# A change to a kernel

A Trainium2 kernel in raw Bass. Each change is traced through the code before it is run; then its result is given, and at the end why.

## The inputs

The reference program's inputs, by name, type and shape:

~~~text
x: float32 [12500, 128]
src: int32 [212500]
dst: int32 [212500]
edge_type_16: int32 [212500]
L0_gnn_weight: float32 [8, 128, 128]
L0_gnn_w_comp: float32 [16, 8]
L0_gnn_h_bias: float32 [128]
L1_gnn_W_neigh: float32 [128, 128]
L1_gnn_W_self: float32 [128, 128]
L1_gnn_b_self: float32 [128]
~~~

## The kernel

This version passes the check below. Parts that the changes do not touch are left out, as marked.

~~~python
import concourse.bass as bass
from concourse import mybir
# ... lines 3 to 8 stand in the diff
DVE_ONLY = [mybir.EngineType.DVE]
P = 128
WIN = 16
CPG = 8
UNROLL = 8
SLOTS = 8
AHEAD = 4
# ... lines 16 to 18 left out
LAG = 3
FAR = 65536.0
EPS = 1e-5
def gnn_kernel(nc, x_in, src, dst, etype, weight, w_comp, h_bias, w_neigh, w_self, b_self, x1_rows, out):
    n_nodes, d = x_in.shape
    (n_edges,) = src.shape
    n_bases = weight.shape[0]
    n_rels = w_comp.shape[0]
    assert d == P and n_rels * CPG == P and weight.shape[1] == d and weight.shape[2] == d
    group_edges = CPG * P
    full_chunks = n_edges // P
    rest_edges = n_edges - full_chunks * P
    etiles = -(-n_edges // (P * P))
    chunks = etiles * P
    groups = chunks // CPG
    bodies = groups // UNROLL
    last_tile_chunks = full_chunks - (etiles - 1) * P
    assert 0 < last_tile_chunks < P and rest_edges > 0 and groups % UNROLL == 0
    last_group = groups - 1
    last_group_chunks = full_chunks - last_group * CPG
    assert 0 < last_group_chunks < CPG
# ... lines 40 to 42 left out
    tiles_p = -(-ntiles // UNROLL) * UNROLL
    nodes_p = tiles_p * P
    nbodies = tiles_p // UNROLL
# ... lines 46 to 51 stand in the diff
            return ctx.enter_context(nc.sbuf_tensor(name, shape, dt))
        def pb(name, shape):
            return ctx.enter_context(nc.psum_tensor(name, shape, F32))
        def sem(name):
            return ctx.enter_context(nc.semaphore(name))
        acc = sb("acc", [P, 2, nodes_p])
        xin = sb("xin", [P, 2, TPH, d])
        xout = sb("xout", [P, 2, TPH, d])
        rows = sb("rows", [P, SLOTS, CPG, d])
        idx = sb("idx", [P, SLOTS, CPG], I32)
        src_t = sb("src_t", [P, chunks + SLOTS * CPG], I32)
        rel_t = sb("rel_t", [P, chunks])
        base = sb("base", [1, chunks], I32)
        span = sb("span", [1, 2], I32)
        ident = sb("ident", [P, P])
        onesm = sb("onesm", [P, P])
        lane_i = sb("lane_i", [P, WIN], I32)
# ... lines 69 to 71 left out
        rel_of_p = sb("rel_of_p", [P, 1])
        wc_blk = sb("wc_blk", [P, CPG, n_bases])
        bias_col = sb("bias_col", [P, 1])
        bself = sb("bself", [1, d])
        wn = sb("wn", [P, d])
        ws = sb("ws", [P, d])
        stage = sb("stage", [P, TPH, P])
        xt = sb("xt", [P, TPH, P])
        rdeg = sb("rdeg", [P, QUAD])
        stats = sb("stats", [P, 2, TPH, 6])
        mv = sb("mv", [P, TPH, 2])
        std = sb("std", [P, TPH])
        rstd = sb("rstd", [P, TPH])
        shift = sb("shift", [P, TPH])
        epst = sb("epst", [P, 1])
        due_i = sb("due_i", [P, etiles], I32)
        due = sb("due", [P, etiles])
        late = sb("late", [P, 2])
# ... lines 90 to 95 stand in the diff
            assert taken[0] <= nodes_p
            return acc[:, 1, taken[0] - words:taken[0]]
        a = first_layer(2 * CPG * n_bases * WIN).rearrange("p (u c b n) -> p u c b n", u=2, c=CPG, b=n_bases)
        sums = first_layer(2 * CPG * n_bases * WIN)
# ... lines 100 to 106 stand in the diff
        work2 = acc[:, 1, 0:chunks].rearrange("p (t e) -> p t e", t=etiles)
        work3 = xt[:, 1, :]
        base0 = first_layer(chunks).bitcast(I32)
        src_i = sums[:, 0:chunks].rearrange("p (t e) -> p t e", t=etiles).bitcast(I32)
        dst_i = halves[:, 0:chunks].rearrange("p (t e) -> p t e", t=etiles).bitcast(I32)
# ... lines 112 to 119 stand in the diff
                  for z in zps]
        lbank = [z[:, 0] for z in zbanks]
        class Sweep:
            def __init__(self, n):
# ... lines 124 to 131 stand in the diff
                self.a_ready = sem(f"a_ready{n}")
                self.z_done = sem(f"z_done{n}")
                self.z_copied = sem(f"z_copied{n}")
# ... lines 135 to 139 left out
        class Norm:
            def __init__(self, n):
# ... lines 142 to 153 left out
                self.added = sem(f"q_added{n}")
# ... lines 155 to 164 left out
        w1 = Sweep("_o1")
        first_in = w1.gathered
# ... lines 167 to 172 left out
        s_pad = sem("s_pad")
        s_ids = sem("s_ids")
        s_w = sem("s_w")
        s_const = sem("s_const")
# ... lines 177 to 182 stand in the diff
        s_relf = sem("s_relf")
        s_lo = sem("s_lo")
        s_tr = sem("s_tr")
        s_trc = sem("s_trc")
        s_rowp = sem("s_rowp")
        quads = [(q, min(TPH, etiles - q)) for q in range(0, etiles, TPH)]
        with nc.Block() as block:
# ... lines 190 to 196 stand in the diff
                    sp.dma_start(tile[0:last_tile_chunks, etiles - 1, :],
                                 dram[(etiles - 1) * P * P:full_chunks * P].rearrange("(p e) -> p e", e=P)).then_inc(s_ids, 16)
                    sp.dma_start(tile[last_tile_chunks:last_tile_chunks + 1, etiles - 1, 0:rest_edges],
# ... lines 200 to 205 stand in the diff
                sp.dma_start(bself[0:1, :], b_self.rearrange("(p o) -> p o", p=1)).then_inc(s_w, 16)
                sp.wait_ge(s_blk0, 1)
                for c in range(CPG):
                    sp.dma_start(wc_blk[c * n_rels:(c + 1) * n_rels, c, :], w_comp).then_inc(s_w, 16)
            @block.gpsimd
            def _(pool):
                nc.gpsimd.iota(lane_i[:, :], pattern=[[1, WIN]], base=0, channel_multiplier=0).then_inc(s_const, 1)
                nc.gpsimd.iota(part_i[:, :], pattern=[[0, 1]], base=0, channel_multiplier=1).then_inc(s_const, 1)
                nc.gpsimd.iota(due_i[:, :], pattern=[[2 * QUAD, etiles]], base=(1 - LAG) * QUAD,
                               channel_multiplier=0).then_inc(s_const, 1)
                nc.gpsimd.memset(ident[:, :], 0.0).then_inc(s_pl, 1)
                pool.wait_ge(s_pl, 1)
                nc.gpsimd.affine_select(out=ident[:, :], in_=ident[:, :], compare_op=ALU.not_equal, fill=1.0, base=0,
                                        pattern=[[-1, P]], channel_multiplier=1).then_inc(s_const, 1)
                nc.gpsimd.memset(wc_blk[:, :, :], 0.0).then_inc(s_blk0, 1)
                nc.gpsimd.memset(src_t[:, chunks:chunks + SLOTS * CPG], 0).then_inc(s_const, 1)
                pool.wait_ge(w1.idx_ready, 1)
                for s in range(AHEAD):
                    for c in range(CPG):
                        pool.indirect_dma_start(
                            out=rows[:, s, c, :], out_offset=None, in_=x_in,
                            in_offset=bass.IndirectOffsetOnAxis(ap=idx[:, s, c:c + 1], axis=0)).then_inc(first_in[s], 16)
            @block.scalar
            def _(act):
                act.wait_ge(s_first, 16)
                nc.scalar.copy(work3, src_i[:, 0, :]).then_inc(s_firstf, 1)
                act.wait_ge(s_firstt, 1)
                nc.scalar.copy(idx[:, :, :].rearrange("p s c -> p (s c)"), tps[0][:, 0, 0:SLOTS * CPG]).then_inc(w1.idx_ready, SLOTS)
                act.wait_ge(s_ids, 96)
                nc.scalar.copy(work0, src_i).then_inc(s_srcf, 1)
                act.wait_ge(s_bias, 16)
                part = nodes_p // len(quads)
                for k, (q, m) in enumerate(quads):
# ... lines 239 to 257 stand in the diff
                dve.wait_ge(s_dl, 3)
                nc.vector.tensor_scalar(late[:, 1:2], late[:, 0:1], float(P // 2), float(QUAD), ALU.is_ge,
# ... lines 260 to 268 left out
                nc.vector.tensor_copy(rel_of_p[:, :], rel_of_p_i[:, :])
# ... lines 270 to 288 left out
                for k, (q, m) in enumerate(quads):
                    dve.wait_ge(s_trr, k + 1)
                    nc.vector.tensor_copy(rel_t[:, q * P:(q + m) * P].rearrange("p (t e) -> p t e", t=m),
                                          tps[1][:, 0:m, :]).then_inc(s_relc, 1)
# ... lines 293 to 301 left out
                nc.vector.tensor_scalar(flags[0:1, 2:3], flags[0:1, 0:1], float(WIN), None, ALU.is_lt).then_inc(s_dl, 1)
                dve.wait_ge(s_dl, 18)
# ... lines 304 to 309 stand in the diff
            def _(pe):
                pe.wait_ge(s_const, 4)
                pe.wait_ge(s_firstf, 1)
                nc.tensor.transpose(tps[0][:, 0, :], work3, ident[:, :]).then_inc(s_firstt, 1)
                pe.wait_ge(w1.idx_ready, SLOTS)
                pe.wait_ge(s_relf, 1)
                pe.wait_ge(s_srcf, 1)
                for k, (q, m) in enumerate(quads):
                    if k:
                        pe.wait_ge(s_relc, k)
                    for j in range(m):
                        last = nc.tensor.transpose(tps[1][:, j, :], work2[:, q + j, :], ident[:, :])
                    last.then_inc(s_trr, 1)
                    if k == 0:
                        for j in range(m):
                            last = nc.tensor.transpose(tps[0][:, j, :], work0[:, q + j, :], ident[:, :])
                        last.then_inc(s_tr, 1)
                pe.wait_ge(s_lo, 2)
                for k, (q, m) in enumerate(quads):
                    if k >= 2:
                        pe.wait_ge(s_relc, len(quads) + k - 1)
                    for j in range(m):
                        last = nc.tensor.matmul(lbank[k % 2][0:1, j, :], lo[:, q + j:q + j + 1], ident[:, :],
                                                start=True, stop=True)
                    last.then_inc(s_rowp, 1)
                pe.wait_ge(s_relc, 2 * len(quads) - 1)
                nc.tensor.matmul(lbank[0][0:1, 0, :], wide, ident[:, :], start=True, stop=True)
                nc.tensor.matmul(lbank[0][0:1, 1, :], late[:, 0:1], ident[:, :], start=True, stop=True).then_inc(s_rowp, 1)
                for k, (q, m) in enumerate(quads):
                    if k:
                        pe.wait_ge(s_trc, k)
                        for j in range(m):
                            last = nc.tensor.transpose(tps[0][:, j, :], work0[:, q + j, :], ident[:, :])
                        last.then_inc(s_tr, 1)
# ... lines 344 to 348 left out
        def gather_groups(pool, w, table, first=0):
# ... lines 350 to 366 left out
        def gather_in_line(pool, w, table, first=0):
            for g in range(first, groups):
                if g >= SLOTS:
                    pool.wait_ge(w.z_done, g - SLOTS + 1 + 2)
                pool.sem_inc(w.turn, 1)
                real = last_group_chunks + 1 if g == last_group else CPG
                for c in range(real):
# ... lines 374 to 377 left out
                    ).then_inc(w.gathered[g % SLOTS], 16 if c < real - 1 else 16 * (CPG - real + 1))
        def forget_gathers(pool, w):
            for s in range(SLOTS):
                pool.wait_ge(w.gathered[s], groups // SLOTS * 16 * CPG)
            pool.dma_reset(range(w.gathered[0].num, w.gathered[-1].num + 1))
        def stage_first_indices(w):
            for s in range(SLOTS):
                nc.scalar.copy(idx[:, s, :], src_t[:, s * CPG:(s + 1) * CPG]).then_inc(w.idx_ready, 1)
        def stage_indices(w, i, u):
            nc.scalar.copy(idx[:, u % SLOTS, :],
                           src_t[:, bass.ds((i * UNROLL + u + SLOTS) * CPG, CPG)]).then_inc(w.idx_ready, 1)
        def rows_in(pe, w, i, u):
            pe.wait_ge(w.gathered[u % SLOTS], (i * (UNROLL // SLOTS) + u // SLOTS + 1) * 16 * CPG)
        def make_onehot(i, u):
            r = rel_t[:, bass.ds((i * UNROLL + u) * CPG, CPG)]
            return nc.vector.tensor_tensor(oh1[:, u % 2], r.unsqueeze(2).to_broadcast([P, CPG, WIN]),
                                           lane[:, :].unsqueeze(1).to_broadcast([P, CPG, WIN]), ALU.is_equal)
        def add_group(dve, w, i, u, ready, kinds):
            _, starts = nc.values_load_multi_w_load_instructions(
                base[0:1, bass.ds((i * UNROLL + u) * CPG, CPG)], engines=DVE_ONLY, min_val=0, max_val=n_nodes,
# ... lines 398 to 400 left out
            for c in range(CPG):
                target = acc[:, 0:kinds, bass.ds(starts[c], WIN)]
                if c:
                    dve.wait_ge(w.rmw, i * (UNROLL * (CPG - 1)) + u * (CPG - 1) + c)
                add = nc.vector.tensor_tensor(target, target, yps[u % 2][:, 0:kinds, c, :], ALU.add)
                add.then_inc(w.rmw if c < CPG - 1 else w.group_added, 1)
        def next_sweep(dve, w):
            nc.vector.tensor_scalar(lane[:, :], lane[:, :], float(WIN), None, ALU.add).then_inc(w.moved, 1)
# ... lines 409 to 445 stand in the diff
            nc.scalar.copy(zsb[:, u % 2], zps[u % 2][:, :, :, :]).then_inc(w.z_copied, 1)
            if indices:
                stage_indices(w, i, u)
        def scale_onehot(dve, w, i, u):
            g = i * UNROLL + u
# ... lines 451 to 459 stand in the diff
            dve.wait_ge(w.onehot, g + 1)
            nc.vector.tensor_tensor(
                a[:, u % 2], oh1[:, u % 2].unsqueeze(2).to_broadcast([P, CPG, n_bases, WIN]),
                wcp[:, h, u % HALF, :].rearrange("p (c b) -> p c b", c=CPG).unsqueeze(3)
                .to_broadcast([P, CPG, n_bases, WIN]), ALU.mult).then_inc(w.a_ready, 1)
        def basis_sums(pe, w, i, u):
            g = i * UNROLL + u
# ... lines 467 to 477 stand in the diff
            for c in range(CPG):
                last = nc.tensor.matmul(zps[u % 2][:, c], rows[:, u % SLOTS, c, :], a[:, u % 2, c],
                                        start=True, stop=True)
            last.then_inc(w.z_done, 1)
        def project(pe, w, i, u):
# ... lines 483 to 485 left out
            for b in range(n_bases):
                last = nc.tensor.matmul(yps[u % 2][:, 0], wb[:, b, :], zsb[:, u % 2, :, b, :],
                                        start=(b == 0), stop=(b == n_bases - 1))
            last.then_inc(w.y_done, 1)
# ... lines 490 to 495 left out
        def plain_sums(pe, w, i, u):
# ... lines 497 to 501 left out
            for c in range(CPG):
                last = nc.tensor.matmul(yps[u % 2][:, 0, c], rows[:, u % SLOTS, c, :], oh1[:, u % 2, c],
                                        start=True, stop=True)
            last.then_inc(w.z_done, 1)
        def load_rows(sp, n, k, table):
            sp.wait_ge(n.added, k + 1)
            sp.dma_start(xin[:, 0], table[bass.ds(k * QUAD, QUAD), :].rearrange("(t p) f -> p t f", p=P)
                         ).then_inc(n.loaded, 16)
# ... lines 510 to 513 left out
        def load_last_rows(sp, n, table, after):
            sp.wait_ge(n.added, after + 2)
            sp.dma_start(xin[:, 0, 0, :], table[last_quad * QUAD:full_ntiles * P, :]).then_inc(n.loaded, 16)
            sp.dma_start(xin[0:rest_nodes, 0, 1, :], table[full_ntiles * P:n_nodes, :]).then_inc(n.loaded, 16)
        def stage_sums(act, n, k, m=TPH):
            act.wait_ge(n.product, k + 1)
            nc.scalar.copy(stage[:, 0:m], acc[:, 0, bass.ds(k * QUAD, m * P)]).then_inc(n.staged, 1)
# ... lines 521 to 530 left out
        def turn_sums(pe, n, k, m=TPH):
            pe.wait_ge(n.added, k + 1)
            pe.wait_ge(n.staged, k + 1)
            for j in range(m):
                last = nc.tensor.transpose(tps[1][:, j, :], stage[:, j, :], ident[:, :])
            last.then_inc(n.product, 1)
        def turn_x1(pe, n, k, loaded, count, s=0, m=TPH):
            pe.wait_ge(n.xt_ready, k + 1)
            pe.wait_ge(loaded, count)
            for j in range(m):
                last = nc.tensor.transpose(tps[0][:, j, :], xin[:, s, j, :], ident[:, :])
            last.then_inc(n.turned, 1)
        def copy_x1t(act, n, k, m=TPH):
            act.wait_ge(n.product, k + 1)
            act.wait_ge(n.turned, k + 1)
            nc.scalar.copy(xt[:, 0:m, :], tps[0][:, 0:m, :]).then_inc(n.xt_ready, 1)
        def both_products(pe, n, k, m=TPH):
            pe.wait_ge(n.added, k + 1)
            pe.wait_ge(n.xt_ready, k + 2)
            pe.wait_ge(n.staged, k + 1)
            for j in range(m):
                nc.tensor.matmul(tps[1][:, j, :], stage[:, j, :], wn[:, :], start=True, stop=False)
                nc.tensor.matmul(tps[1][:, j, :], xt[:, j, :], ws[:, :], start=False, stop=False)
                last = nc.tensor.matmul(tps[1][:, j, :], onesm[0:1, :], bself[0:1, :], start=False, stop=True)
            last.then_inc(n.product, 1)
        def free_rows_out(dve, n, k):
            dve.wait_ge(n.stored, (k + 1) * 16)
        def add_rows(dve, n, k, loaded, count, s=0, m=TPH):
            dve.wait_ge(n.product, k + 2)
            dve.wait_ge(loaded, count)
            nc.vector.tensor_tensor(xout[:, s, 0:m], xin[:, s, 0:m], tps[1][:, 0:m, :], ALU.add).then_inc(n.added, 1)
        def tile_stats(dve, n, k, s=0, m=TPH):
            dve.wait_ge(n.added, k + 2)
            dve.sem_inc(n.step_v, 1)
            for j in range(m):
                last = nc.vector.bn_stats(stats[:, 0, j, :], xout[:, s, j, :])
            last.then_inc(n.bn, 1)
            dve.wait_ge(n.bn, k + 1)
            dve.sem_inc(n.step_v, 1)
            for j in range(m):
                last = nc.vector.bn_aggr(mv[:, j, :], stats[:, 0, j, :])
            last.then_inc(n.stats, 1)
# ... lines 573 to 582 left out
        def normalise(act, n, k, s=0, m=TPH):
            act.wait_ge(n.factors, k + 1)
            act.sem_inc(n.step_a, 1)
            for j in range(m):
                last = nc.scalar.activation(xout[:, s, j, :], xout[:, s, j, :], ACT.Identity, bias=shift[:, j:j + 1],
                                            scale=rstd[:, j:j + 1])
            last.then_inc(n.norm, 1)
        def store_rows(sp, n, k, table):
            sp.wait_ge(n.norm, k + 2)
            sp.dma_start(table[bass.ds(k * QUAD, QUAD), :].rearrange("(t p) f -> p t f", p=P),
                         xout[:, 0]).then_inc(n.stored, 16)
# ... lines 594 to 602 left out
        assert full_ntiles == last_quad * TPH + 1
        w2 = Sweep("_o2")
        n1, n2 = Norm("_o1"), Norm("_o2")
        with nc.If(in_order):
            degrees_zero = sem("degrees_zero")
            last_tiles = ntiles - last_quad * TPH
            late_quad = last_quad - 1
            assert bodies - LAG == late_quad
# ... lines 611 to 628 stand in the diff
                    store_last_rows(sp, n1, x1_rows)
                    sp.wait_ge(n1.stored, (late_quad + 1) * 16)
                    sp.wait_ge(n1.stored_late, 48)
                    load_rows(sp, n2, 0, x1_rows)
                    load_late_rows(sp, n2, x1_rows)
                    with sp.Fori(0, late_quad - 1) as k:
                        load_rows(sp, n2, k + 1, x1_rows)
                        store_rows(sp, n2, k, out)
                    load_last_rows(sp, n2, x1_rows, late_quad - 1)
                    store_rows(sp, n2, late_quad - 1, out)
                    store_late_rows(sp, n2, out)
                    store_last_rows(sp, n2, out)
                    sp.wait_ge(n2.stored, (late_quad + 1) * 16)
                    sp.wait_ge(n2.stored_late, 48)
                @block.gpsimd
                def _(pool):
                    gather_in_line(pool, w1, x_in, first=AHEAD)
                    pool.wait_ge(n1.stored, (late_quad + 1) * 16)
                    pool.wait_ge(n1.stored_late, 48)
                    pool.sem_inc(w1.turn, 1)
                    gather_in_line(pool, w2, x1_rows[0:n_nodes, :])
                @block.scalar
                def _(act):
                    act.sem_inc(w1.z_copied, 2)
                    act.sem_inc(n1.norm, 1)
                    def layer1(i, quads_too, end=False):
                        k = i - LAG
                        for u in range(UNROLL):
# ... lines 657 to 663 left out
                            if u == 0:
                                act.wait_ge(w1.group_added, i * UNROLL + 2)
# ... lines 666 to 670 left out
                            if u == UNROLL - LAST and end:
                                act.wait_ge(w1.group_added, groups - LAST + 2)
# ... lines 673 to 678 left out
                    act.wait_ge(w1.group_added, groups + 2)
# ... lines 680 to 686 left out
                    def layer2(i, quads_too, end=False):
                        k = i - LAG
                        for u in range(UNROLL):
# ... lines 690 to 693 left out
                            if u == 6 and quads_too:
                                normalise(act, n2, k)
                            if u == UNROLL - LAST and end:
                                copy_x1t(act, n2, late_quad)
                            if u == UNROLL - 1 and end:
                                roots(act, n2, late_quad)
                    with act.Fori(0, LAG) as i:
                        layer2(i, False)
                    with act.Fori(LAG, bodies - 1) as i:
                        layer2(i, True)
                    layer2(bodies - 1, True, end=True)
                    normalise(act, n2, late_quad, 1)
                    copy_x1t(act, n2, last_quad, last_tiles)
                    roots(act, n2, last_quad)
                    normalise(act, n2, last_quad, 0, last_tiles)
# ... lines 709 to 714 stand in the diff
                    def zero_quad(k):
                        nc.vector.tensor_copy(acc[:, 0, bass.ds(k * QUAD, QUAD)],
                                              zero[:, 0:1].to_broadcast([P, QUAD])).then_inc(n1.zeroed, 1)
                    def layer1(i, quads_too, end=False):
                        k = i - LAG
                        for u in range(UNROLL):
                            scale_onehot(dve, w1, i, u)
                            if u == UNROLL - LAST + 2 and end:
                                tile_factors(dve, n1, late_quad)
                            if u:
                                add_group(dve, w1, i, u - 1, w1.y_done, 1)
                            if u == 2 and quads_too:
# ... lines 727 to 730 left out
                            if u == 4 and quads_too:
                                tile_factors(dve, n1, k)
                            if u == UNROLL - LAST + 1 and end:
                                add_rows(dve, n1, late_quad, n1.loaded_late, 16, 1)
                                zero_quad(late_quad)
                                tile_stats(dve, n1, late_quad, 1)
                        add_group(dve, w1, i, UNROLL - 1, w1.y_done, 1)
                    dve.sem_inc(n1.start, 1)
                    with dve.Fori(0, LAG) as i:
# ... lines 740 to 743 left out
                    dve.wait_ge(n1.stored, (late_quad + 1) * 16)
# ... lines 745 to 752 left out
                    dve.sem_inc(n2.added, 1)
# ... lines 754 to 775 left out
                    with dve.Fori(0, LAG) as i:
                        layer2(i, False)
                    with dve.Fori(LAG, bodies - 1) as i:
                        layer2(i, True)
                    layer2(bodies - 1, True, end=True)
                    tile_factors(dve, n2, late_quad)
                    dve.wait_ge(w2.group_added, groups + 2)
                    stage_means(dve, n2, last_quad, last_tiles)
                    dve.wait_ge(n2.stored, (late_quad + 1) * 16)
                    add_rows(dve, n2, last_quad, n2.loaded, (late_quad + 2) * 16, 0, last_tiles)
                    tile_stats(dve, n2, last_quad, 0, last_tiles)
                    tile_factors(dve, n2, last_quad)
                @block.tensor
                def _(pe):
                    pe.sem_inc(w1.wc_ready, 2)
# ... lines 791 to 796 stand in the diff
                            project(pe, w1, i, u)
                            if u == 1 and quads_too:
                                turn_sums(pe, n1, i - LAG)
                            if u == UNROLL - LAST and end:
                                turn_sums(pe, n1, late_quad)
                    with pe.Fori(0, LAG) as i:
                        layer1(i, False)
                    with pe.Fori(LAG, bodies - 1) as i:
                        layer1(i, True)
                    layer1(bodies - 1, True, end=True)
                    turn_sums(pe, n1, last_quad, last_tiles)
                    pe.wait_ge(n1.added, last_quad + 2)
                    pe.sem_inc(w2.z_done, 2)
                    pe.sem_inc(n2.product, 1)
                    def layer2(i, quads_too, end=False):
                        k = i - LAG
                        for u in range(UNROLL):
                            plain_sums(pe, w2, i, u)
                            if u == 0 and quads_too:
                                turn_x1(pe, n2, k, n2.loaded, (k + 1) * 16)
                            if u == 3 and quads_too:
# ... lines 818 to 826 left out
                    layer2(bodies - 1, True, end=True)
                    turn_x1(pe, n2, last_quad, n2.loaded, (late_quad + 2) * 16, 0, last_tiles)
                    both_products(pe, n2, last_quad, last_tiles)
        with nc.Else():
# ... lines 831 to 833 left out
            with nc.Block() as block:
                @block.gpsimd
                def _(pool):
                    for s in range(AHEAD):
                        pool.wait_ge(first_in[s], 16 * CPG)
                @block.vector
                def _(dve):
                    nc.vector.tensor_copy(base0[0:1, :], base[0:1, :]).then_inc(base_kept, 1)
                    dve.wait_ge(base_kept, 1)
# ... lines 843 to 855 stand in the diff
                        forget_gathers(pool, w)
                    @block.scalar
                    def _(act):
                        act.sem_inc(w.z_copied, 2)
                        stage_first_indices(w)
                        with act.Fori(0, bodies) as i:
                            for u in range(UNROLL):
                                copy_sums(act, w, i, u)
# ... lines 864 to 869 stand in the diff
                                scale_onehot(dve, w, i, u)
                                if u:
                                    add_group(dve, w, i, u - 1, w.y_done, 1)
                            add_group(dve, w, i, UNROLL - 1, w.y_done, 1)
                        dve.wait_ge(w.group_added, groups + 2)
                        next_sweep(dve, w)
                    @block.tensor
                    def _(pe):
# ... lines 878 to 883 stand in the diff
                                project(pe, w, i, u)
                nc.all_engine_barrier(sems_to_clear=w.all)
            with nc.Block() as block:
                @block.scalar
                def _(act):
                    act.sem_inc(n.norm, 1)
                    with act.Fori(0, last_quad) as k:
                        stage_sums(act, n, k)
                        roots(act, n, k)
                        normalise(act, n, k)
                    stage_sums(act, n, last_quad, last_tiles)
                    roots(act, n, last_quad)
                    normalise(act, n, last_quad, 0, last_tiles)
                @block.tensor
                def _(pe):
                    pe.sem_inc(n.product, 1)
                    with pe.Fori(0, last_quad) as k:
                        turn_sums(pe, n, k)
                    turn_sums(pe, n, last_quad, last_tiles)
                @block.vector
                def _(dve):
                    dve.sem_inc(n.added, 1)
                    dve.sem_inc(n.stored, 16)
                    nc.vector.tensor_copy(base[0:1, :], base0[0:1, :]).then_inc(n.start, 1)
                    nc.vector.tensor_copy(lane[:, :], lane_i[:, :])
                    with dve.Fori(0, last_quad) as k:
                        free_rows_out(dve, n, k)
                        add_rows(dve, n, k, n.loaded, (k + 1) * 16)
                        tile_stats(dve, n, k)
                        tile_factors(dve, n, k)
                    dve.wait_ge(n.stored, (last_quad + 1) * 16)
                    add_rows(dve, n, last_quad, n.loaded, (last_quad + 2) * 16, 0, last_tiles)
                    tile_stats(dve, n, last_quad, 0, last_tiles)
                    tile_factors(dve, n, last_quad)
                @block.gpsimd
                def _(pool):
                    pool.wait_ge(n.start, 1)
                    def zero_both(k):
                        pool.wait_ge(n.product, k + 2)
                        pool.sem_inc(n.step_p, 1)
                        nc.gpsimd.tensor_copy(acc[:, :, bass.ds(k * QUAD, QUAD)],
                                              zero[:, 0:1].unsqueeze(2).to_broadcast([P, 2, QUAD]))
                    with pool.Fori(0, last_quad) as k:
                        zero_both(k)
                    zero_both(last_quad)
                @block.sync
                def _(sp):
                    with sp.Fori(0, last_quad) as k:
                        load_rows(sp, n, k, x_in)
                        store_rows(sp, n, k, x1_rows)
                    load_last_rows(sp, n, x_in, last_quad - 1)
                    store_last_rows(sp, n, x1_rows)
                    sp.wait_ge(n.stored, (last_quad + 1) * 16)
                    sp.wait_ge(n.stored_late, 32)
            nc.all_engine_barrier(sems_to_clear=n.all)
            with nc.Fori(0, span_v + 1, WIN):
                with nc.Block() as block:
                    @block.gpsimd
                    def _(pool):
                        gather_groups(pool, w, x1_rows[0:n_nodes, :])
                        forget_gathers(pool, w)
                    @block.scalar
                    def _(act):
                        stage_first_indices(w)
                        with act.Fori(0, bodies) as i:
                            for u in range(UNROLL):
                                free_slot(act, w, i, u)
                    @block.vector
                    def _(dve):
                        dve.sem_inc(w.group_added, 2)
                        with dve.Fori(0, bodies) as i:
                            for u in range(UNROLL):
                                plain_onehot(dve, w, i, u)
                                if u:
                                    add_group(dve, w, i, u - 1, w.z_done, 2)
                            add_group(dve, w, i, UNROLL - 1, w.z_done, 2)
                        dve.wait_ge(w.group_added, groups + 2)
                        next_sweep(dve, w)
                    @block.tensor
                    def _(pe):
                        pe.sem_inc(w.z_done, 2)
                        with pe.Fori(0, bodies) as i:
                            for u in range(UNROLL):
                                plain_sums(pe, w, i, u)
                nc.all_engine_barrier(sems_to_clear=w.all)
            with nc.Block() as block:
                @block.scalar
                def _(act):
                    act.sem_inc(n.norm, 1)
                    act.sem_inc(n.xt_ready, 1)
                    with act.Fori(0, last_quad) as k:
                        copy_x1t(act, n, k)
                        roots(act, n, k)
                        normalise(act, n, k)
                    copy_x1t(act, n, last_quad, last_tiles)
                    roots(act, n, last_quad)
                    normalise(act, n, last_quad, 0, last_tiles)
                @block.tensor
                def _(pe):
                    pe.sem_inc(n.product, 1)
                    with pe.Fori(0, last_quad) as k:
                        turn_x1(pe, n, k, n.loaded, (k + 1) * 16)
                        both_products(pe, n, k)
                    turn_x1(pe, n, last_quad, n.loaded, (last_quad + 2) * 16, 0, last_tiles)
                    both_products(pe, n, last_quad, last_tiles)
                @block.vector
                def _(dve):
                    dve.sem_inc(n.added, 1)
                    dve.sem_inc(n.stored, 16)
                    with dve.Fori(0, last_quad) as k:
                        stage_means(dve, n, k)
                        free_rows_out(dve, n, k)
                        add_rows(dve, n, k, n.loaded, (k + 1) * 16)
                        tile_stats(dve, n, k)
                        tile_factors(dve, n, k)
                    stage_means(dve, n, last_quad, last_tiles)
                    dve.wait_ge(n.stored, (last_quad + 1) * 16)
                    add_rows(dve, n, last_quad, n.loaded, (last_quad + 2) * 16, 0, last_tiles)
                    tile_stats(dve, n, last_quad, 0, last_tiles)
                    tile_factors(dve, n, last_quad)
                @block.sync
                def _(sp):
                    with sp.Fori(0, last_quad) as k:
                        load_rows(sp, n, k, x1_rows)
                        store_rows(sp, n, k, out)
                    load_last_rows(sp, n, x1_rows, last_quad - 1)
                    store_last_rows(sp, n, out)
                    sp.wait_ge(n.stored, (last_quad + 1) * 16)
                    sp.wait_ge(n.stored_late, 32)
_INS = ["x", "src", "dst", "edge_type_16", "L0_gnn_weight", "L0_gnn_w_comp", "L0_gnn_h_bias", "L1_gnn_W_neigh",
        "L1_gnn_W_self", "L1_gnn_b_self"]
def kernel(**inputs):
# ... lines 1016 to 1027 left out
    x1_rows = nc.dram_tensor("x1_rows", (-(-n_nodes // step) * step, d), F32, kind="Internal").ap()
# ... lines 1029 to 1032 left out
~~~

## The check

Each version is built for the chip and then run in the instruction-level simulator with its race detector on. The run must end, and the outputs must be finite and agree with the reference within bounds. A version can fail by a data race, a semaphore race, a deadlock, NaN or inf, wrong values, a read of memory that it has not written, or a refusal by the build. The simulator fills memory that was never written with NaN and refuses most reads of bytes that still belong to an earlier tile.

## Change 1, to the kernel above

~~~diff
--- before.py
+++ after.py
@@ -3,6 +3,7 @@
 from contextlib import ExitStack
 F32 = mybir.dt.float32
 I32 = mybir.dt.int32
+BF16 = mybir.dt.bfloat16
 ALU = mybir.AluOpType
 ACT = mybir.ActivationFunctionType
 AX = mybir.AxisListType.X
@@ -46,6 +47,9 @@
     assert nodes_p >= n_nodes + WIN and rest_nodes > 0 and tiles_p == TPH * bodies
     last_quad = n_nodes // QUAD
     HALF = UNROLL // 2
+    BODY = UNROLL * CPG
+    last_body_chunks = full_chunks - (bodies - 1) * BODY
+    assert 0 < last_body_chunks < BODY
     ctx = ExitStack()
     with ctx:
         def sb(name, shape, dt=F32):
@@ -90,6 +94,8 @@
         flags = sb("flags", [1, 4])
         zero = sb("zero", [P, 1])
         oh1 = sb("oh1", [P, 2, CPG, WIN])
+        rel_b = sb("rel_b", [BODY, bodies + 1, P], BF16)
+        pick = sb("pick", [BODY, UNROLL, CPG, n_rels], BF16)
         taken = [0]
         def first_layer(words):
             taken[0] += words
@@ -100,7 +106,6 @@
         zsb = sums.rearrange("p (u c b n) -> p u c b n", u=2, c=CPG, b=n_bases)
         halves = first_layer(2 * 2 * HALF * P)
         eoh = halves[:, 0:2 * HALF * P].rearrange("p (h q e) -> p h q e", h=2, q=HALF)
-        erep = halves[:, 2 * HALF * P:2 * 2 * HALF * P].rearrange("p (h q e) -> p h q e", h=2, q=HALF).bitcast(I32)
         wb = first_layer(n_bases * d).rearrange("p (b o) -> p b o", b=n_bases)
         work0 = first_layer(chunks).rearrange("p (t e) -> p t e", t=etiles)
         work1 = first_layer(chunks).rearrange("p (t e) -> p t e", t=etiles)
@@ -112,8 +117,12 @@
         lo = stats[:, 0, :, :].rearrange("p a b -> p (a b)")[:, 0:etiles]
         hi = stats[:, 1, :, :].rearrange("p a b -> p (a b)")[:, 0:etiles]
         wide = mv[:, 0, 0:1]
+        rel_i = rows[0:BODY, AHEAD:SLOTS].rearrange("p s c f -> p (s c f)")[:, 0:bodies * P].rearrange(
+            "p (b e) -> p b e", b=bodies).bitcast(I32)
         zps = [pb(f"zps{i}", [P, CPG, n_bases, WIN]) for i in range(2)]
-        yps = [pb(f"yps{i}", [P, 2, 2, CPG, WIN])[:, 0] for i in range(2)]
+        ybanks = [pb(f"yps{i}", [P, 2, 2, CPG, WIN]) for i in range(2)]
+        yps = [y[:, 0] for y in ybanks]
+        spread = [y[:, 1].rearrange("p k c n -> p (k c n)").rearrange("p (q e) -> p q e", q=HALF // 2) for y in ybanks]
         tps = [pb(f"tps{i}", [P, TPH, P]) for i in range(2)]
         wcp = tps[0][:, :, :].rearrange("p t e -> p (t e)").rearrange("p (h q k) -> p h q k", h=2, q=HALF)
         zbanks = [z[:, :, :, :].rearrange("p c b n -> p (c b n)").rearrange("p (k t e) -> p k t e", k=2, t=TPH)
@@ -124,8 +133,7 @@
                 self.idx_ready = sem(f"idx_ready{n}")
                 self.turn = sem(f"turn{n}")
                 self.gathered = [sem(f"gathered{n}_{s}") for s in range(SLOTS)]
-                self.relations_in = [sem(f"relations_in{n}_{h}") for h in range(2)]
-                self.relations_tail = sem(f"relations_tail{n}")
+                self.spread = sem(f"spread{n}")
                 self.eoh_ready = sem(f"eoh_ready{n}")
                 self.wc_ready = sem(f"wc_ready{n}")
                 self.onehot = sem(f"onehot{n}")
@@ -177,6 +185,9 @@
         s_blk0 = sem("s_blk0")
         s_bias = sem("s_bias")
         s_pl = sem("s_pl")
+        s_etype = sem("s_etype")
+        s_pick = sem("s_pick")
+        s_relb = sem("s_relb")
         s_dl = sem("s_dl")
         s_al = sem("s_al")
         s_srcf = sem("s_srcf")
@@ -190,7 +201,7 @@
             @block.sync
             def _(sp):
                 sp.dma_start(src_i[:, 0, :], src[0:P * P].rearrange("(p e) -> p e", e=P)).then_inc(s_first, 16)
-                sp.wait_ge(s_pad, 2)
+                sp.wait_ge(s_pad, 3)
                 for dram, tile, t0 in ((dst, dst_i, 0), (src, src_i, 1)):
                     sp.dma_start(tile[:, t0:etiles - 1, :],
                                  dram[t0 * P * P:(etiles - 1) * P * P].rearrange("(t p e) -> p t e", p=P, e=P)).then_inc(s_ids, 16)
@@ -200,6 +211,12 @@
                                  dram[full_chunks * P:n_edges].rearrange("(p e) -> p e", p=1)).then_inc(s_ids, 16)
                     if tile is dst_i:
                         sp.dma_start(bias_col[:, :], h_bias.rearrange("(p o) -> p o", o=1)).then_inc(s_bias, 16)
+                sp.dma_start(rel_i[:, 0:bodies - 1, :], etype[0:(bodies - 1) * BODY * P].rearrange("(b p e) -> p b e", p=BODY, e=P)
+                             ).then_inc(s_etype, 16)
+                sp.dma_start(rel_i[0:last_body_chunks, bodies - 1, :],
+                             etype[(bodies - 1) * BODY * P:full_chunks * P].rearrange("(p e) -> p e", e=P)).then_inc(s_etype, 16)
+                sp.dma_start(rel_i[last_body_chunks:last_body_chunks + 1, bodies - 1, 0:rest_edges],
+                             etype[full_chunks * P:n_edges].rearrange("(p e) -> p e", p=1)).then_inc(s_etype, 16)
                 sp.dma_start(wb, weight.rearrange("b i o -> i b o")).then_inc(s_w, 16)
                 sp.dma_start(wn[:, :], w_neigh).then_inc(s_w, 16)
                 sp.dma_start(ws[:, :], w_self).then_inc(s_w, 16)
@@ -239,19 +256,26 @@
                     act.wait_ge(s_tr, k + 1)
                     nc.scalar.copy(src_t[:, q * P:(q + m) * P], tps[0][:, 0:m, :]).then_inc(s_trc, 1)
                     nc.scalar.copy(acc[:, 0, k * part:(k + 1) * part], bias_col[:, 0:1].to_broadcast([P, part])).then_inc(s_set, 1)
+                act.wait_ge(s_etype, 48)
+                nc.scalar.copy(rel_b[:, 0:bodies, :], rel_i).then_inc(s_relb, 1)
                 act.wait_ge(s_dl, 1)
                 nc.scalar.activation(std[:, 0:1], onesm[:, 0:1], ACT.Sqrt).then_inc(s_al, 1)
                 act.wait_ge(s_al, 1)
                 act.wait_ge(s_set, len(quads))
+                act.wait_ge(s_relb, 1)
             @block.vector
             def _(dve):
                 nc.vector.memset(dst_i[:, etiles - 1, :], int(FAR)).then_inc(s_pad, 1)
                 nc.vector.memset(src_i[:, etiles - 1, :], 0).then_inc(s_pad, 1)
+                nc.vector.memset(rel_i[:, bodies - 1, :], 0).then_inc(s_pad, 1)
+                nc.vector.memset(rel_b[:, bodies, :], 0.0)
                 nc.vector.memset(onesm[:, :], 1.0)
                 nc.vector.memset(epst[:, :], EPS)
                 nc.vector.memset(zero[:, :], 0.0)
                 dve.wait_ge(s_const, 5)
                 nc.vector.tensor_copy(lane[:, :], lane_i[:, :])
+                nc.vector.tensor_copy(pick[:, :, :, :].rearrange("p u c r -> p (u c) r"),
+                                      ident[0:BODY, 0:BODY].unsqueeze(2).to_broadcast([BODY, BODY, n_rels])).then_inc(s_pick, 1)
                 nc.vector.tensor_scalar(rel_of_p_i[:, :], part_i[:, :], n_rels - 1, None, ALU.bitwise_and).then_inc(s_dl, 1)
                 nc.vector.tensor_copy(due[:, :], due_i[:, :]).then_inc(s_dl, 1)
                 nc.vector.tensor_copy(late[:, 0:1], part_i[:, :]).then_inc(s_dl, 1)
@@ -304,6 +328,7 @@
                 nc.vector.scalar_tensor_tensor(out=span[0:1, 1:2], in0=flags[0:1, 1:2], scalar=0.0,
                                                in1=flags[0:1, 2:3], op0=ALU.is_le, op1=ALU.mult).then_inc(s_dl, 1)
                 dve.wait_ge(s_dl, 19)
+                dve.wait_ge(s_pick, 1)
                 dve.wait_ge(s_w, 16 * (4 + CPG))
                 dve.wait_ge(s_bias, 16)
             @block.tensor
@@ -409,37 +434,13 @@
             nc.vector.tensor_scalar(base[0:1, :], base[0:1, :], float(WIN), float(n_nodes), ALU.add,
                                     ALU.min).then_inc(w.moved, 1)
             dve.wait_ge(w.moved, 2)
-        def load_relations_by_body(sp, w):
-            def relations(i, h, count):
-                for q in range(count):
-                    g0 = (i * UNROLL + h * HALF + q) * group_edges
-                    one = etype[g0:g0 + group_edges] if isinstance(g0, int) else etype[bass.ds(g0, group_edges)]
-                    sp.dma_start(erep[:, h, q, :],
-                                 one.rearrange("(c e) -> c e", c=CPG).unsqueeze(1).to_broadcast([CPG, n_rels, P])
-                                 ).then_inc(w.relations_in[h], 16)
-            def last_half():
-                e0 = full_chunks * P
-                part = last_group_chunks * n_rels
-                sp.dma_start(erep[part:part + n_rels, 1, HALF - 1, 0:rest_edges],
-                             etype[e0:n_edges].rearrange("(c e) -> c e", c=1).to_broadcast([n_rels, rest_edges])
-                             ).then_inc(w.relations_tail, 16)
-                sp.wait_ge(w.relations_tail, 16)
-                relations(bodies - 1, 1, HALF - 1)
-                g0 = last_group * group_edges
-                sp.dma_start(erep[0:part, 1, HALF - 1, :],
-                             etype[g0:e0].rearrange("(c e) -> c e", e=P).unsqueeze(1)
-                             .to_broadcast([last_group_chunks, n_rels, P])).then_inc(w.relations_in[1], 16)
-            def load(i):
-                first = isinstance(i, int) and i == 0
-                last = isinstance(i, int) and i == bodies - 1
-                for h in range(2):
-                    if not first:
-                        sp.wait_ge(w.eoh_ready, i * 2 + h - 1)
-                    if last and h:
-                        last_half()
-                    else:
-                        relations(i, h, HALF)
-            return load
+        def spread_relations(pe, w, i, h):
+            pe.wait_ge(w.eoh_ready, i * 2 + h + 1)
+            for q in range(HALF):
+                last = nc.tensor.matmul(spread[q // 2][:, q % 2, :],
+                                        pick[:, h * HALF + q, :, :].rearrange("p c r -> p (c r)"),
+                                        rel_b[:, bass.ds(i, 1), :].rearrange("p o e -> p (o e)"), start=True, stop=True)
+            last.then_inc(w.spread, 1)
         def copy_sums(act, w, i, u, indices=True):
             act.wait_ge(w.y_done, i * UNROLL + u + 1)
             act.wait_ge(w.z_done, i * UNROLL + u + 1 + 2)
@@ -451,9 +452,11 @@
             h = u // HALF
             if u % HALF == 0:
                 dve.wait_ge(w.wc_ready, i * 2 + h + 1)
-                dve.wait_ge(w.relations_in[h], (i + 1) * 16 * HALF)
-                nc.vector.tensor_scalar(eoh[:, h], erep[:, h], rel_of_p[:, 0:1], None,
-                                        ALU.is_equal).then_inc(w.eoh_ready, 1)
+                dve.wait_ge(w.spread, i * 2 + h + 1)
+                for m in range(2):
+                    last = nc.vector.tensor_scalar(eoh[:, h, m * 2:m * 2 + 2], spread[m], rel_of_p[:, 0:1], None,
+                                                   ALU.is_equal)
+                last.then_inc(w.eoh_ready, 1)
             make_onehot(i, u).then_inc(w.onehot, 1)
             dve.wait_ge(w.z_done, g + 1)
             dve.wait_ge(w.wc_ready, i * 2 + h + 1 + 2)
@@ -467,11 +470,12 @@
             h = u // HALF
             if u % HALF == 0:
                 pe.wait_ge(w.a_ready, g + 1)
-                pe.wait_ge(w.eoh_ready, i * 2 + h + 1)
+                pe.wait_ge(w.eoh_ready, i * 2 + h + 1 + 1)
                 for q in range(HALF):
                     last = nc.tensor.matmul(wcp[:, h, q, :], eoh[:, h, q, :],
                                             wc_blk[:, :, :].rearrange("p c b -> p (c b)"), start=True, stop=True)
                 last.then_inc(w.wc_ready, 1)
+                spread_relations(pe, w, i + h, 1 - h)
             pe.wait_ge(w.z_copied, g + 1)
             pe.wait_ge(w.a_ready, g + 1 + 1)
             rows_in(pe, w, i, u)
@@ -611,18 +615,11 @@
             with nc.Block() as block:
                 @block.sync
                 def _(sp):
-                    load = load_relations_by_body(sp, w1)
-                    for i in range(LAG + 1):
-                        load(i)
                     load_rows(sp, n1, 0, x_in)
                     load_late_rows(sp, n1, x_in)
-                    with sp.Fori(LAG + 1, bodies - 1) as i:
-                        load(i)
-                        load_rows(sp, n1, i - LAG, x_in)
-                        store_rows(sp, n1, i - LAG - 1, x1_rows)
-                    load(bodies - 1)
-                    load_rows(sp, n1, late_quad - 1, x_in)
-                    store_rows(sp, n1, late_quad - 2, x1_rows)
+                    with sp.Fori(0, late_quad - 1) as k:
+                        load_rows(sp, n1, k + 1, x_in)
+                        store_rows(sp, n1, k, x1_rows)
                     load_last_rows(sp, n1, x_in, late_quad - 1)
                     store_rows(sp, n1, late_quad - 1, x1_rows)
                     store_late_rows(sp, n1, x1_rows)
@@ -709,6 +706,7 @@
                 @block.vector
                 def _(dve):
                     dve.sem_inc(w1.a_ready, 1)
+                    dve.sem_inc(w1.eoh_ready, 1)
                     dve.sem_inc(w1.group_added, 2)
                     dve.sem_inc(n1.added, 1)
                     dve.sem_inc(n1.stored, 16)
@@ -791,6 +789,7 @@
                     pe.sem_inc(w1.z_done, 2)
                     pe.sem_inc(w1.y_done, 2)
                     pe.sem_inc(n1.product, 1)
+                    spread_relations(pe, w1, 0, 0)
                     def layer1(i, quads_too, end=False):
                         for u in range(UNROLL):
                             basis_sums(pe, w1, i, u)
@@ -843,13 +842,6 @@
             nc.all_engine_barrier()
             with nc.Fori(0, span_v + 1, WIN):
                 with nc.Block() as block:
-                    @block.sync
-                    def _(sp):
-                        load = load_relations_by_body(sp, w)
-                        load(0)
-                        with sp.Fori(1, bodies - 1) as i:
-                            load(i)
-                        load(bodies - 1)
                     @block.gpsimd
                     def _(pool):
                         gather_groups(pool, w, x_in)
@@ -864,6 +856,7 @@
                     @block.vector
                     def _(dve):
                         dve.sem_inc(w.a_ready, 1)
+                        dve.sem_inc(w.eoh_ready, 1)
                         dve.sem_inc(w.group_added, 2)
                         with dve.Fori(0, bodies) as i:
                             for u in range(UNROLL):
@@ -878,6 +871,7 @@
                         pe.sem_inc(w.wc_ready, 2)
                         pe.sem_inc(w.z_done, 2)
                         pe.sem_inc(w.y_done, 2)
+                        spread_relations(pe, w, 0, 0)
                         with pe.Fori(0, bodies) as i:
                             for u in range(UNROLL):
                                 basis_sums(pe, w, i, u)
~~~

### Trace

1. Hunks, in order.
 - `BF16`; `BODY = 64`; `last_body_chunks`; a new assert.
 - New SBUF tensors `rel_b [64, bodies+1, 128]` bf16 and `pick [64, 8, 8, n_rels]` bf16. `erep` is removed.
 - `rel_i`: an int32 view of `rows[0:64, AHEAD:SLOTS]`.
 - `ybanks[i] = [P,2,2,CPG,WIN]`; `yps` is `[:,0]`, and the new `spread` is `[:,1]` of the same tensors.
 - `relations_in` and `relations_tail` are replaced by `spread`. New `s_etype`, `s_pick`, `s_relb`.
 - Sync: `s_pad` 3, and three loads of `etype` into `rel_i`. ACT casts `rel_i` to `rel_b`. DVE memsets and builds `pick`.
 - `load_relations_by_body` is replaced by `spread_relations` on PE.
 - `scale_onehot` reads `spread`. `basis_sums` waits one higher on `eoh_ready` and calls `spread_relations(pe, w, i + h, 1 - h)`.
 - The sync loop for layer 1 is rewritten. `sem_inc(eoh_ready, 1)` and a first `spread_relations(…, 0, 0)` appear in both branches.

2. Sizes. `n_rels * CPG == P` gives `n_rels` = 16. `yps` and `spread` each take 2·8·16 = 256 fp32; together 512 fp32, exactly 2 KiB, one bank. The views of `tps` and `zps` point to `TPH` = 4 and `n_bases` = 8: two `zps` of two banks, two `tps` and two `ybanks` make 8 banks. `spread` splits as q = 2, e = 128, so it fits. `rel_i` has 4·8·128 = 4096 words per partition for `bodies*128`; this holds up to 32 bodies. The count is not worked out here, and the space sum is not formed.

3. Setup writes. Do the gathers hit `rel_i`? The pool gathers only slots `range(AHEAD)`, 0 to 3, in that block, while `rel_i` lies in slots 4 to 7. The padding memset covers body `bodies-1` on 64 partitions, and sync waits `s_pad` 3 before the loads. ACT waits `s_etype` 48 for three DMAs of 16. `rel_b` body `bodies` is zeroed by DVE; bodies 0 to `bodies-1` come from ACT, which waits `s_relb`. Every row of `rel_b` is written before the next block reads it.

4. `pick`. The `s_const` increments are three iotas, `affine_select` and the `src_t` memset: 5. DVE waits 5, so `ident` is complete. `pick[p, uc, r] = ident[p, uc]`. The matmul has K = 64, M = 128, N = 128, both operands bf16, and output [(c r), e] = the relation of chunk u·8+c. Relations 0 to 15 are exact in bf16. Legal and correct.

5. Semaphore values. `eoh_ready` starts at 1. `spread_relations(0,0)` waits 1 and passes; `spread` becomes 1. DVE at (0,0) waits `spread` 1, then `eoh_ready` is 2. `basis_sums(0)` waits 2, then `spread(0,1)` waits 0+1+1 = 2, so `spread` becomes 2. At u = 4 DVE waits `spread` 2 and `eoh_ready` becomes 3; `spread(1,0)` waits 3. For body i, half 1: PE waits 2i+3. The last body calls `spread(bodies, 0)`, which reads the zeroed row. No cycle and no missing count.

6. Are the values in `spread` overwritten too early? Each new spread follows the `eoh` that consumed the old one, by that wait. The matmuls use `start=True`, which clears bits over the bank shared with `yps`. Do they split an accumulation group of `project`? PE issues all `n_bases` matmuls of a project without a break, and spread matmuls come only inside `basis_sums`. In the other direction, clearing bits leaves spread data in place. The sums stay right.

7. Now the bank itself. The Trainium skill's PSUM page says a TensorE write and a VectorE read on one bank × quadrant at once are a collision, even at disjoint columns, so ordering must be by bank. Both halves span all 128 partitions. Question: can DVE's read of `spread[1]` meet PE's write of `yps[1]`?

8. Body i, around u = 3 and 4. PE order: `basis_sums(3)`, `project(3)` writing `yps[1]`, `basis_sums(4)`. DVE order: `scale_onehot(3)`, `add_group(2)`, `scale_onehot(4)`, `add_group(3)`. `scale_onehot(4)` begins with `wait_ge(w.wc_ready, 2i+2)`; with the initial 2 this was met long before. Then comes `wait_ge(w.spread, 2i+2)`, met by the spread issued at u = 0. Nothing there waits for `y_done` of group 3. So `eoh` reads `spread[1]` in `ybanks[1]` as soon as `add_group(2)` has gone by, while `project(3)` may be writing `yps[1]` in that bank. In the other direction, `project(3)` needs its z copy and a free `yps[1]`; its wait lines are left out, but `add_group(1)`, which frees that buffer, precedes `eoh(4)`.

9. Second pair: `add_group(3)` against the spread matmuls of `basis_sums(4)`. PE waits `eoh_ready` 2i+3, writes `wcp`, increments `wc_ready`, then writes `spread[0]` and `spread[1]`. DVE is released by `wc_ready` for `a(4)`, then reads `yps[1]` in `add_group(3)`. The y it needs was finished before `basis_sums(4)`. No printed DVE wait before `add_group(3)` names the new `spread(i+1, 0)`, and `add_group(3)` comes after the `eoh` that PE waits on. PE writes bank 1 while DVE may read bank 1. The long multiply for `a(4)` makes them usually apart in time but orders nothing.

10. The u = 0 boundary for comparison. `add_group(7)` precedes `eoh(0)` on DVE and waits for `project(7)`; PE then waits for `eoh_ready`. Both directions are ordered, since the add for group 7 is not deferred past the body end. Only the half at u = 4 is exposed.

11. Does the older code keep such order? `wcp` holds both halves in `tps[0]`, and PE's `wait_ge(w.a_ready, g + 1)` before writing makes all DVE reads of the other half finish first. Bank discipline was held there, while `spread` beside `yps` has no such wait at u = 4.

12. Removed sync loads: the new loop loads quad k+1 and stores k for k = 0 to `late_quad - 2`, after quad 0 up front. Loads 0 to `late_quad - 1` and stores 0 to `late_quad - 2` match the old counts, given `bodies - LAG == late_quad`. Closed.

13. Weighing: data flow, counts and numbers hold. The standing fault is the shared y bank at u = 4, in every body and in either branch, with PE and DVE unordered. The omitted waits in `project` and `add_group` could order it only by naming later events, which is unlikely. The expectation is a PSUM bank conflict reported as a data race.

Verdict before the run: it fails with a data race (chance of passing: 21 in 100).

### Result

The version failed with a data race.

~~~text
PsumBankConflict: PSUM bank conflict (core 0): PE WRITE(yps1) and the earlier DVE READ(yps1) both use PSUM bank 5, partitions 0-31, and nothing orders them: the earlier instruction is DVE instruction #76 and engine PE is only synchronized with DVE instructions through #66.
Prior Instruction I-11738 : DVE TensorScalarPtr out=[dt.float32@acc_set+18176:[[26624, 128], [1, 256]]] in=[dt.float32@yps1_set+256:[[512, 128], [1, 256]], dt.float32@rel_of_p_set:[[1, 128], [1, 1]]] op0=AluOpType.is_equal reverse0=False op1=AluOpType.bypass reverse1=False apply_transpose=False is_tensor_scalar_addr=False is_scalar_tensor_tensor=False is_tensor_tensor_scan=False negate_second_output=False  update:S[eoh_ready_o1]++1
Current Instruction I-15983 :  PE Matmult wait:S[z_copied_o1]>=R[PE_tmp_15980] out=[dt.float32@yps1_set:[[512, 128], [1, 128]]] in=[dt.float32@acc_set+16384:[[26624, 128], [128, 8], [1, 16]], dt.float32@acc_set+19456:[[26624, 128], [1, 128]]] start_tensor_calc=True stop_tensor_calc=False tile_size=(128, 128) tile_position=(0, 0) 
~~~

## Trying a fix

Step 8 found this: DVE #76 is `eoh` reading `spread[1]` (`yps1_set+256`, bank 5), and PE's write is `project(3)`. #66 fits `a(3)`. Step 9 holds too. Adding group 3 before `scale_onehot(4)` orders both directions, in both branches; a single wait would not.

~~~diff
--- before.py
+++ after.py
@@ -717,8 +717,10 @@
                         k = i - LAG
                         for u in range(UNROLL):
+                            if u == HALF:
+                                add_group(dve, w1, i, u - 1, w1.y_done, 1)
                             scale_onehot(dve, w1, i, u)
                             if u == UNROLL - LAST + 2 and end:
                                 tile_factors(dve, n1, late_quad)
-                            if u:
+                            if u and u != HALF:
                                 add_group(dve, w1, i, u - 1, w1.y_done, 1)
                             if u == 2 and quads_too:
@@ -861,6 +863,8 @@
                         with dve.Fori(0, bodies) as i:
                             for u in range(UNROLL):
+                                if u == HALF:
+                                    add_group(dve, w, i, u - 1, w.y_done, 1)
                                 scale_onehot(dve, w, i, u)
-                                if u:
+                                if u and u != HALF:
                                     add_group(dve, w, i, u - 1, w.y_done, 1)
                             add_group(dve, w, i, UNROLL - 1, w.y_done, 1)
~~~

`add_group(3)` waits for `project(3)`, so `eoh(4)` reads after that write; PE's next spread waits for `eoh_ready`, so it follows the add's reads. Group 3 needs only `a(3)`, already issued, so no cycle appears, and every count stays. The risk lies in left-out norm steps of ACT and in setup or the other branch, where the first stop may hide a fault. These weigh less than the closed order. Chance of passing: 85 in 100.

The patched version passed the check.

The run confirms the order in the `_o1` branch, though not on a chip. The patch cures the fault and keeps all of the change, giving up the overlap of group 4's one-hot work with `project(3)`. The forecast's "Group 3 needs only `a(3)`" is false: `project(3)` also waits for `z_copied`. The edit to the other branch was not tested alone, and no message showed a fault there.

## Why change 1 failed

The deciding rule, order by bank × quadrant, comes from the Trainium skill's PSUM page and agrees with the message. Before the change `erep` lay in SBUF and the second half of each `yps` bank was unused, so the comparison touched no PSUM bank. By that page a chip is exposed too: if the two overlap in time it raises `PSUM_COLLISION` and the read mostly returns wrong data. Not run on a chip.

The trace in hindsight. The forecast was right, and step 8 decided it: it named the buffers and the body position. Step 6's "spread matmuls come only inside `basis_sums`" is false: the first `spread_relations` call of each branch stands before the loop. No group of `project` is open there, so the step's conclusion stays.

The message settles step 2's open body count: a row of 26624 words gives `nodes_p` 13312, 104 tiles, 26 bodies, so `rel_i` uses 3328 of 4096 words. It also settles step 13's doubt whether the omitted waits in `project` order the pair: PE was synchronized only through #66.

Step 9's second pair, `add_group(3)` against the spread matmuls of `basis_sums(4)`, is not in the message; the printed lines leave it unordered. The patched version orders it, since the add now precedes the comparison that PE waits for. The "usually apart in time" there is a guess. Step 13's "in either branch" was shown only for `_o1`.

To carry over. When a new PSUM tile is put in the unused columns of a bank that another buffer uses, check every pair of different engines whose accesses share that bank and a 32-partition quadrant, and for each one find the waits that, with each engine's own program order, order the new reads and writes against the old buffer's.
